# A change to a kernel

A Trainium2 kernel in raw Bass. Each change is traced through the code before it is run; then its result is given, and at the end why.

## The inputs

From the reference program:

~~~python
kernel_name = 'mk_recurrent_d1_jaxref_r8_2ecb94'
~~~

The reference program's inputs, by name, type and shape:

~~~text
L0_attn_hidden_states: float32 [8, 512, 256]
L0_attn_q_a_w: float32 [192, 256]
L0_attn_q_a_ln_w: float32 [192]
L0_attn_q_b_w: float32 [3072, 192]
L0_attn_kv_a_w: float32 [128, 256]
L0_attn_kv_a_ln_w: float32 [64]
L0_attn_kv_b_w: float32 [4096, 64]
L0_attn_o_w: float32 [256, 2048]
L0_ffn_w1: float32 [8, 256, 1024]
L0_ffn_b1: float32 [8, 1024]
L0_ffn_w2: float32 [8, 1024, 256]
L0_ffn_b2: float32 [8, 256]
~~~

## The kernel

This version passes the check below. Parts that the changes do not touch are left out, as marked.

~~~python
from contextlib import ExitStack
import numpy as np
import concourse.bass as bass
from concourse import mybir
FP32 = mybir.dt.float32
FP32R = mybir.dt.float32r
FP16 = mybir.dt.float16
ALU = mybir.AluOpType
ACT = mybir.ActivationFunctionType
P = 128
BATCH, SEQ, DIM = 8, 512, 256
TOKENS = BATCH * SEQ
HEADS, NOPE, ROPE, VDIM = 16, 128, 64, 128
QK = NOPE + ROPE
Q_LORA, KV_LORA = 192, 64
EXPERTS, FF = 8, 1024
CAP = SEQ // EXPERTS
LN_EPS, RMS_EPS = 1e-5, 1e-6
SCALE = QK ** -0.5
ROPE_THETA = 10000.0
TILES = SEQ // P
KD = DIM // P
GROUPS = 4
GH = HEADS // GROUPS
HW = KV_LORA + ROPE
GW = GH * HW
LATENT = Q_LORA + KV_LORA + ROPE
PAIRS = HEADS // 2
UNITS = HEADS * TILES
FT = FF // P
LAG_E, MIX = 1, 13
LAG_H, LAG_L = (4, 5), (6, 7)
MIXED_TURN, PROJECT = 20, 24
LATENT_STEPS, FLIP_STEPS = (5, 13, 21, 29), (19, 27, 35, 39)
LAG_Q = 3
ROPE_STEP, NOPE_STEP, ROTATE_STEP, ADD_STEP = -22, -10, -12, -8
QUERY_H, QUERY_L = -3, -1
TANH_STEP, GATE_STEPS, OUT_STEPS = 44, (46, 50), (17, 18)
BY_TENSOR, BLOCKS = 2, ((0, 3), (3, 6), (6, 10))
BLOCK_STEPS = ((4, 5, 6), (4, 4, 4))
LAST_MIX, LAST_TURN = (2, 3), 5
STORE_HEADS, GATE_HEADS, TOKENS_HEADS, RESIDUAL_HEADS = (5, 6), (7, 8), (10, 11, 12, 13), (14, 15)
P_SCALE = 2.0 ** 12
C_SCALE = 2.0 ** 8
OUT_SCALE = 0.5 / (P_SCALE * C_SCALE)
LW = KV_LORA + 1
NEG = -3.0e38
def fp(ap):
    return ap.bitcast(FP32)
def build(nc, x, q_a_w, q_a_ln, q_b_w, kv_a_w, kv_a_ln, kv_b_w, o_w, w1, b1, w2, b2, cos_t, sin_t, out):
    z_dram = nc.dram_tensor("z_scratch", [TOKENS, DIM], FP32, kind="Internal").ap()
    xt_dram = nc.dram_tensor("xt_scratch", [P, 2, KD, TOKENS], FP32, kind="Internal").ap()
    ctx = ExitStack()
    with ctx:
        def sb(name, shape, dt=FP32, where=ctx):
            return where.enter_context(nc.sbuf_tensor(name, shape, dt))
        bank = [ctx.enter_context(nc.psum_tensor(f"bank{i}", [P, 512], FP32)) for i in range(8)]
        keep = dict(
            ident=sb("ident", [P, P]),
            xs=sb("xs", [P, 2, KD, SEQ], FP32R),
            s_zst=ctx.enter_context(nc.semaphore("z_stored")),
            s_xs=ctx.enter_context(nc.semaphore("tokens_loaded")),
            minus_half=sb("minus_half", [P, TILES]),
            wa_h=sb("wa_h", [P, KD, LATENT], FP32R),
            wa_l=sb("wa_l", [P, KD, LATENT], FP32R),
            wq_h=sb("wq_h", [P, 2, HEADS * HW], FP32R),
            wq_l=sb("wq_l", [P, 2, HEADS * HW], FP32R),
            wo_h=sb("wo_h", [P, PAIRS, DIM], FP32R),
            wo_l=sb("wo_l", [P, PAIRS, DIM], FP32R),
            warm=sb("warm", [P, 1]),
            b1t=sb("b1t", [P, EXPERTS * FT]),
            mask=sb("mask", [P, SEQ]),
            mean_sq=sb("mean_sq", [P, 2, 2]),
            rms=sb("rms", [P, 2, 2]),
        )
        for name in ("rope", "mask_made", "rms_eps_added", "rms_ready", "query_latents_scaled", "keys_normed", "key_products",
                     "latents_scaled", "latents_hi_made", "query_products", "queries_turned", "queries_hi_made",
                     "queries_split", "first_turned", "latents_split", "rope_rows_swapped_even", "rope_rows_swapped_odd"):
            keep["s_" + name] = ctx.enter_context(nc.semaphore(name))
        keep["s_swapped"] = keep["s_rope_rows_swapped_even"], keep["s_rope_rows_swapped_odd"]
        with ExitStack() as early:
            keep.update(
                x_in=sb("x_in", [P, 2, BATCH // 2, DIM], where=early),
                xn=sb("xn", [P, 2, BATCH // 2, DIM], where=early),
                xt_h_even=sb("xt_h_even", [P, KD, P * BATCH], FP32R, early),
                xt_l_even=sb("xt_l_even", [P, KD, P * BATCH], FP32R, early),
                w1_in=sb("w1_in", [P, 2, KD, FF], where=early),
                w2_in=sb("w2_in", [P, FT, DIM], where=early),
                wo_in=sb("wo_in", [P, 2, KD, 2 * VDIM], where=early),
                wqn=sb("wqn", [P, 2, 2, 2 * P], where=early),
                wqr=sb("wqr", [P, 2, 2 * P], where=early),
                wkv=sb("wkv", [P, 2, 2, 2, KV_LORA], where=early),
                wot=sb("wot", [P, 2, DIM], where=early),
                wa_in=sb("wa_in", [P, 3, DIM], where=early),
            )
        keep.update(
            keyt_h=sb("keyt_h", [P, 2, 2, SEQ], FP32R),
            keyt_l=sb("keyt_l", [P, 2, 2, SEQ], FP32R),
            qlt_h=sb("qlt_h", [P, 2, 2, SEQ], FP32R),
            qlt_l=sb("qlt_l", [P, 2, SEQ], FP32R),
            keyt_f=sb("keyt_f", [P, 2, 2, P]),
            cos_turned=sb("cos_turned", [P, SEQ]),
            sin_turned=sb("sin_turned", [P, SEQ]),
            rope_rows=sb("rope_rows", [P, 2, SEQ]),
            rope_swap=sb("rope_swap", [P, 2, SEQ]),
            qt_h=sb("qt_h", [P, 2, 2, SEQ - P], FP32R),
            qt_l=sb("qt_l", [P, 2, 2, SEQ - P], FP32R),
            qt=sb("qt", [P, 2, 2, SEQ]),
            raw=sb("raw", [P, 2, LATENT]),
            q_lat=sb("q_lat", [P, 2, 2 * P]),
            keys=sb("keys", [P, 2, HW + KV_LORA]),
            values=sb("values", [P, 2, KV_LORA]),
            lat=sb("lat", [P, 2 * TILES, 2, LW + 1], FP16),
            cos=sb("cos", [P, TILES, ROPE]),
            sin=sb("sin", [P, TILES, ROPE]),
            turn=sb("turn", [P, 2, ROPE]),
        )
        with ExitStack() as own:
            first = front(nc, own, ctx, bank, keep, x, q_a_w, q_a_ln, q_b_w, kv_a_w, kv_a_ln, kv_b_w, o_w, b1, w1, w2, b2, cos_t,
                          sin_t, xt_dram, z_dram)
        with ExitStack() as own:
            then = attend(nc, own, ctx, bank, keep, xt_dram, z_dram, x, out)
        with nc.Block() as block:
            @block.sync
            def _(sp):
                first["sync"](sp)
                then["sync"](sp)
            @block.gpsimd
            def _(pool):
                first["gpsimd"](pool)
                then["gpsimd"](pool)
            @block.scalar
            def _(act):
                first["scalar"](act)
                then["scalar"](act)
            @block.vector
            def _(dve):
                first["vector"](dve)
                then["vector"](dve)
            @block.tensor
            def _(pe):
                first["tensor"](pe)
                then["tensor"](pe)
def root(pool, keep, copied, done, t):
    rms = keep["rms"][:, t % 2, :]
    pool.wait_ge(*copied)
    pool.tensor_scalar(rms, keep["mean_sq"][:, t % 2, :], RMS_EPS, None, ALU.add).then_inc(keep["s_rms_eps_added"], 1)
    pool.wait_ge(keep["s_rms_eps_added"], done + 1)
    pool.tensor_tensor(rms, rms, keep["minus_half"][:, 0:2], ALU.pow).then_inc(keep["s_rms_ready"], 1)
def scale_queries(engine, keep, done, t):
    raw, q_lat, rms = keep["raw"], keep["q_lat"], keep["rms"][:, t % 2, 0:1]
    engine.wait_ge(keep["s_rms_ready"], done + 1)
    engine.tensor_scalar(q_lat[:, t % 2, 0:Q_LORA], raw[:, t % 2, 0:Q_LORA], rms, None, ALU.mult)
    engine.tensor_scalar(q_lat[:, t % 2, Q_LORA:], raw[:, t % 2, P:Q_LORA], rms, None, ALU.mult) \
        .then_inc(keep["s_query_latents_scaled"], 1)
def normed(engine, keep, done, b, t):
    raw, keys, turn, lat, cos, sin = (keep[n] for n in ("raw", "keys", "turn", "lat", "cos", "sin"))
    rms = keep["rms"][:, t % 2, 1:2]
    engine.wait_ge(keep["s_rms_ready"], done + 1)
    engine.wait_ge(keep["s_latents_hi_made"], done + 1)
    for first in (0, HW):
        engine.tensor_scalar(keys[:, t % 2, first:first + KV_LORA], raw[:, t % 2, Q_LORA:Q_LORA + KV_LORA], rms, None,
                             ALU.mult)
    src = raw[:, t % 2, Q_LORA + KV_LORA:]
    engine.wait_ge(keep["s_keys_normed"], done)
    engine.tensor_tensor(turn[:, 0, :], src, cos[:, t, :], ALU.mult)
    engine.tensor_tensor(turn[:, 1, :].rearrange("p (a f) -> p a f", a=2),
                         src.rearrange("p (a f) -> p a f", a=2)[:, ::-1, :],
                         sin[:, t, :].rearrange("p (a f) -> p a f", a=2), ALU.mult).then_inc(keep["s_key_products"], 1)
    engine.wait_ge(keep["s_key_products"], done + 1)
    engine.tensor_tensor(keys[:, t % 2, KV_LORA:HW], turn[:, 0, :], turn[:, 1, :],
                         ALU.add).then_inc(keep["s_keys_normed"], 1)
    row = b % 2 * TILES + t
    scaled = keep["values"][:, t % 2, :]
    engine.tensor_scalar(scaled, keys[:, t % 2, 0:KV_LORA], C_SCALE, None, ALU.mult).then_inc(keep["s_latents_scaled"], 1)
    engine.wait_ge(keep["s_latents_scaled"], done + 1)
    engine.tensor_copy(lat[:, row, 0, 0:KV_LORA], scaled).then_inc(keep["s_latents_hi_made"], 1)
    engine.wait_ge(keep["s_latents_hi_made"], 1 + done + 1)
    engine.tensor_tensor(lat[:, row, 1, 0:KV_LORA], scaled, lat[:, row, 0, 0:KV_LORA], ALU.subtract) \
        .then_inc(keep["s_latents_split"], 1)
    engine.wait_ge(keep["s_latents_split"], done + 1)
def swap_rope_rows(sp, keep, copied, n, heads=(0, 1)):
    sp.wait_ge(*copied)
    half = ROPE // 2
    for first in (ROPE * hh for hh in heads):
        for a, b in ((first, first + half), (first + half, first)):
            sp.dma_start(keep["rope_swap"][a:a + half, n % 2, :], keep["rope_rows"][b:b + half, n % 2, :]) \
                .then_inc(keep["s_swapped"][n % 2], 16)
def rotate(engine, keep, n):
    rows, swap = keep["rope_rows"][:, n % 2, :], keep["rope_swap"][:, n % 2, :]
    if n >= 2:
        engine.wait_ge(keep["s_queries_split"], 2 * (n - 1))
    engine.wait_ge(keep["s_swapped"][n % 2], 4 * 16 * (n // 2 + 1))
    engine.tensor_tensor(rows, rows, keep["cos_turned"][:, :], ALU.mult)
    engine.tensor_tensor(swap, swap, keep["sin_turned"][:, :], ALU.mult).then_inc(keep["s_query_products"], 1)
def add_rotated(engine, keep, copied, n):
    rows, swap, qt = keep["rope_rows"][:, n % 2, :], keep["rope_swap"][:, n % 2, :], keep["qt"]
    engine.wait_ge(*copied)
    engine.wait_ge(keep["s_query_products"], n + 1)
    if n >= 2:
        engine.wait_ge(keep["s_queries_split"], 2 * (n - 1) + 1)
    engine.tensor_tensor(qt[KV_LORA:, n % 2, 0, :], rows[KV_LORA:], swap[KV_LORA:], ALU.add)         .then_inc(keep["s_first_turned"], 1)
    engine.wait_ge(keep["s_first_turned"], n + 1)
    engine.tensor_tensor(qt[0:ROPE, n % 2, 1, :], rows[0:ROPE], swap[0:ROPE], ALU.add).then_inc(keep["s_queries_turned"], 1)
    engine.wait_ge(keep["s_queries_turned"], n + 1)
def query_hi(act, keep, n, hh):
    act.wait_ge(keep["s_queries_turned"], n + 1)
    act.copy(keep["qt_h"][:, n % 2, hh, :], keep["qt"][:, n % 2, hh, P:]).then_inc(keep["s_queries_hi_made"], 1)
def query_lo(dve, keep, n, hh):
    dve.wait_ge(keep["s_queries_hi_made"], 2 * n + hh + 1)
    dve.tensor_tensor(keep["qt_l"][:, n % 2, hh, :], keep["qt"][:, n % 2, hh, P:], fp(keep["qt_h"][:, n % 2, hh, :]),
                      ALU.subtract).then_inc(keep["s_queries_split"], 1)
def three(pe, ps, a_h, a_l, w_h, w_l, first, last):
    for i, (a, w) in enumerate(((a_h, w_h), (a_h, w_l), (a_l, w_h))):
        ins = pe.matmul(ps, a, w, start=(first and i == 0), stop=(last and i == 2))
    return ins
def latents(pe, keep, ps, x_h, x_l):
    for k in range(KD):
        ins = three(pe, ps[:, 0:LATENT], x_h[k], x_l[k], keep["wa_h"][:, k, :], keep["wa_l"][:, k, :], k == 0,
                    k == KD - 1)
    return ins
def flips(pe, keep, ps, t):
    q_lat, ident = keep["q_lat"], keep["ident"]
    pe.transpose(ps[:, 0:P], q_lat[:, t % 2, 0:P], ident[:, :])
    pe.transpose(ps[:, P:2 * P], q_lat[:, t % 2, P:], ident[:, :])
    pe.transpose(ps[:, 2 * P:3 * P], keep["keys"][:, t % 2, 0:HW], ident[:, :])
    return pe.transpose(ps[:, 3 * P:4 * P], keep["keys"][:, t % 2, KV_LORA:], ident[:, :])
def queries(pe, keep, ps, b, j, which):
    cols = slice((2 * j + which) * P, (2 * j + which + 1) * P)
    wq_h, wq_l = keep["wq_h"], keep["wq_l"]
    qlt_h, qlt_l = keep["qlt_h"][:, b % 2], keep["qlt_l"][:, b % 2, :]
    pairs = ((wq_h[:, 0, cols], qlt_h[:, 0, :]), (wq_l[:, 0, cols], qlt_h[:, 0, :]), (wq_h[:, 0, cols], qlt_l),
             (wq_h[:, 1, cols], qlt_h[:, 1, :]), (wq_l[:, 1, cols], qlt_h[:, 1, :]))
    for i, (w, a) in enumerate(pairs):
        ins = pe.matmul(ps[:, :], w, a, start=(i == 0), stop=(i == len(pairs) - 1))
    return ins
def copy_latents(act, keep, ps, t):
    q_lat, mean_sq = keep["q_lat"], keep["mean_sq"]
    act.copy(keep["raw"][:, t % 2, :], ps[:, 0:LATENT])
    act.activation(q_lat[:, t % 2, 0:Q_LORA], ps[:, 0:Q_LORA], ACT.Square, scale=float(Q_LORA) ** -0.5,
                   accum_out=mean_sq[:, t % 2, 0:1])
    return act.activation(q_lat[:, t % 2, Q_LORA:], ps[:, Q_LORA:Q_LORA + KV_LORA], ACT.Square,
                          scale=float(KV_LORA) ** -0.5, accum_out=mean_sq[:, t % 2, 1:2])
def copy_flips(act, keep, ps, b, t):
    cols = slice(t * P, (t + 1) * P)
    act.copy(keep["qlt_h"][:, b % 2, :, cols], ps[:, 0:2 * P].rearrange("p (a c) -> p a c", a=2))
    keys = ps[:, 2 * P:].rearrange("p (a c) -> p a c", a=2)
    if t == 0:
        act.copy(keep["keyt_f"][:, b % 2, :, :], keys)
    return act.copy(keep["keyt_h"][:, b % 2, :, cols], keys)
def copy_rope(act, keep, ps, n):
    return act.copy(keep["rope_rows"][:, n % 2, :], ps[:, :])
def copy_nope(act, keep, ps, n):
    act.copy(keep["qt"][0:KV_LORA, n % 2, 0, :], ps[0:KV_LORA, :])
    return act.copy(keep["qt"][ROPE:, n % 2, 1, :], ps[ROPE:, :])
def low_flips(dve, keep, ps, b, t):
    cols = slice(t * P, (t + 1) * P)
    qlt_h, keyt_h = keep["qlt_h"][:, b % 2], keep["keyt_h"][:, b % 2, :, cols]
    dve.tensor_tensor(keep["qlt_l"][:, b % 2, cols], ps[:, 0:P], fp(qlt_h[:, 0, cols]), ALU.subtract)
    dve.tensor_tensor(qlt_h[64:P, 1, cols], ps[64:P, P:2 * P], fp(qlt_h[64:P, 1, cols]), ALU.subtract)
    return dve.tensor_tensor(keep["keyt_l"][:, b % 2, :, cols], ps[:, 2 * P:].rearrange("p (a c) -> p a c", a=2),
                             fp(keyt_h), ALU.subtract)
def front(nc, own, ctx, bank, keep, x, q_a_w, q_a_ln, q_b_w, kv_a_w, kv_a_ln, kv_b_w, o_w, b1, w1, w2, b2, cos_t, sin_t,
          xt_dram, z_dram):
    def sb(name, shape, dt=FP32):
        return own.enter_context(nc.sbuf_tensor(name, shape, dt))
    def sem(name):
        return ctx.enter_context(nc.semaphore(name))
    ident, minus_half, xs, s_xs, s_zst = (keep[n] for n in ("ident", "minus_half", "xs", "s_xs", "s_zst"))
    HALVES = 2
    UNIT = BATCH // HALVES
    NORMS = TILES * HALVES
    QUARTER = P * BATCH
    PW = 2 * HW
    x_in, xn, w1_in, w2_in, wo_in = (keep[n] for n in ("x_in", "xn", "w1_in", "w2_in", "wo_in"))
    wqn, wqr, wkv, wot, wa_in = (keep[n] for n in ("wqn", "wqr", "wkv", "wot", "wa_in"))
    stats = sb("stats", [P, 2, UNIT, 6])
    mean_var = sb("mean_var", [P, 2, UNIT, 2])
    rstd = sb("rstd", [P, 2, UNIT])
    xt_h = keep["xt_h_even"], sb("xt_h_odd", [P, KD, QUARTER], FP32R)
    xt_l = keep["xt_l_even"], sb("xt_l_odd", [P, KD, QUARTER], FP32R)
    q_ln = sb("q_ln", [P, 2])
    kv_ln = sb("kv_ln", [P, KV_LORA])
    b2_in = sb("b2_in", [P, 2, DIM])
    w1_h, w1_l = sb("w1_h", [P, KD, FF], FP32R), sb("w1_l", [P, KD, FF], FP32R)
    w2_h, w2_l = sb("w2_h", [P, FT, DIM], FP32R), sb("w2_l", [P, FT, DIM], FP32R)
    gelu = sb("gelu", [P, 2, CAP * BATCH])
    act_h = sb("act_h", [P, 3, CAP * BATCH], FP32R)
    act_l = sb("act_l", [P, 3, CAP * BATCH], FP32R)
    z = sb("z", [P, TILES, DIM])
    b1_in = z[0:EXPERTS * FT, 0, 0:P]
    up, down = bank[0:3], bank[3:5]
    WORK = (5, 6, 7)
    LAG = 2
    GAINS, PAIR_LOADS = 4, 16 * 8
    s_x = [sem("x_loaded_even"), sem("x_loaded_odd")]
    s_pair = [sem("pair_weights_loaded_even"), sem("pair_weights_loaded_odd")]
    s_gains = sem("gains_loaded")
    s_bias = sem("bias_loaded")
# ... lines 300 to 325 left out
    BY_SCALAR = ("turn", "bias", "latent", "table", "rope", "nope")
    STEPS = EXPERTS * FT
    jobs = [("norm", (q, k)) for q in range(HALVES) for k in range(KD)] + [("bias", 0)]
    FIRST = len(jobs)
# ... lines 330 to 339 left out
    PARTS_AT = 61
    ROTATE_AT = {59: 0, 61: 1}
# ... lines 342 to 351 left out
    def left(n):
        return (s_work_hi, n + 1) if jobs[n][0] in BY_SCALAR else (s_work_free, freed[n])
    def norm_steps(first):
        return {2 * FT * (q // HALVES - 1) + first + q % HALVES: q for q in range(HALVES, NORMS)}
    STATS_AT, ROOT_AT, NORM_AT = norm_steps(3), norm_steps(4), norm_steps(5)
    GAIN_AT = {step_of["query", p] - 3: p for p in range(PAIRS)}
# ... lines 358 to 361 left out
    def w1_split(s):
        e, k = divmod(s - W1_SPLIT, FT)
        return (e + 1, k) if 0 <= e < EXPERTS - 1 else None
    def w2_splits(s):
        e, i = divmod(s - W2_SPLIT, FT)
        return (e + 1, (2 * i, 2 * i + 1)) if 0 <= i < FT // 2 and 0 <= e < EXPERTS - 1 else (0, ())
    def quarter(q):
        return q // HALVES % 2
    def unit_cols(q):
        return slice(q % HALVES * UNIT * P, (q % HALVES + 1) * UNIT * P)
# ... lines 372 to 379 left out
    def sync(sp):
        def load_x(q):
            if q >= 2:
                sp.wait_ge(s_xn, q - 1)
            sp.dma_start(x_in[:, q % 2], x_rows[:, q // HALVES, q % HALVES * UNIT:(q % HALVES + 1) * UNIT]) \
                .then_inc(s_x[q % 2], 16)
        def load_pair(p):
            if p >= 2:
                sp.wait_ge(s_work, number["output", p - 2] + 1)
            odd, heads = p % 2, slice(2 * p, 2 * p + 2)
            sp.dma_start(wo_in[:, odd], o_rows[:, :, p * 2 * VDIM:(p + 1) * 2 * VDIM]).then_inc(s_pair[odd], 16)
            for to, cols in ((slice(0, Q_LORA), slice(0, Q_LORA)), (slice(Q_LORA, 2 * P), slice(P, Q_LORA))):
                sp.dma_start(wqn[:, odd, :, to], q_b_rows[0:NOPE, heads, cols]).then_inc(s_pair[odd], 16)
                for hh in range(2):
                    sp.dma_start(wqr[hh * ROPE:(hh + 1) * ROPE, odd, to], q_b_rows[NOPE:QK, 2 * p + 1 - hh, cols]) \
                        .then_inc(s_pair[odd], 16)
            sp.dma_start(wkv[:, odd], kv_b_rows[:, heads]).then_inc(s_pair[odd], 16)
        def load_w1(e):
            if e >= 2:
                sp.wait_ge(s_w1s, FT * (e - 1))
            sp.dma_start(w1_in[:, e % 2], w1_rows[:, e]).then_inc(s_w1[e % 2], 16)
        def load_w2(e):
            if e >= 1:
                sp.wait_ge(s_w2s, FT * e)
            sp.dma_start(w2_in[:, :, :], w2_rows[:, e]).then_inc(s_w2, 16)
        def load_b2(e):
            if e >= 2:
                sp.wait_ge(s_z, HALVES * (e - 1))
            sp.dma_start(b2_in[:, e % 2, :], b2[e, :].unsqueeze(0).to_broadcast([P, DIM])) \
                .then_inc(s_b2[e % 2], 16)
        def store_tokens(t):
            sp.wait_ge(*left(number["norm", (HALVES * t + HALVES - 1, KD - 1)]))
            for part, xt in enumerate((xt_h, xt_l)):
                for k in range(KD):
                    sp.dma_start(xt_cols[:, part, k, t], fp(xt[t % 2][:, k]).rearrange("p (b c) -> p b c", c=P)) \
                        .then_inc(s_xt[t % 2], 16)
        def load_first_tokens():
            sp.wait_ge(s_xt[0], 16 * 2 * KD * 2)
            sp.wait_ge(s_xt[1], 16 * 2 * KD)
            for part in range(2):
                sp.dma_start(fp(xs[:, part, :, 0:SEQ - P]), xt_dram[:, part, :, 0:SEQ - P]).then_inc(s_xs, 16)
        def store_z(e):
            sp.wait_ge(s_z, 2 * (e + 1))
            for o in range(2):
                sp.dma_start(z_rows[o][:, e], z[o * CAP:(o + 1) * CAP, :, :]).then_inc(s_zst, 16)
# ... lines 425 to 437 left out
        for e in range(EXPERTS):
# ... lines 439 to 454 left out
            if e == EXPERTS - 2:
                sp.wait_ge(s_w1s, FT * (EXPERTS - 1))
                for i, table in enumerate((cos_t, sin_t)):
                    rows = keep["rope_rows"][:, i, :].rearrange("p (t h f) -> p t h f", t=TILES, h=2)
                    for hh in range(2):
                        sp.dma_start(rows[:, :, hh, :], table.rearrange("(t p) f -> p t f", p=P)).then_inc(s_tables, 16)
            if e == EXPERTS - 1:
                swap_rope_rows(sp, keep, (s_work_hi, number["rope", 0] + 1), 0)
# ... lines 463 to 465 left out
                for part in range(2):
                    for k in range(KD):
                        sp.dma_start(fp(xs[:, part, k, :]), xt_dram[:, part, k, SEQ:2 * SEQ]).then_inc(s_xs, 16)
                sp.wait_ge(s_w1s, FT * EXPERTS)
                swap_rope_rows(sp, keep, (s_work_hi, number["rope", 1] + 1), 1)
# ... lines 471 to 481 left out
    def gpsimd(pool):
        def root_of_variance(q):
            pool.wait_ge(s_var, q + 1)
            pool.tensor_scalar(rstd[:, q % 2], mean_var[:, q % 2, :, 1], LN_EPS, None, ALU.add).then_inc(s_eps, 1)
            pool.wait_ge(s_eps, q + 1)
            pool.tensor_tensor(rstd[:, q % 2], rstd[:, q % 2], minus_half[:, 0:UNIT], ALU.pow).then_inc(s_rstd, 1)
        def gain(p):
            pool.wait_ge(s_gains, 16 * GAINS)
            pool.wait_ge(s_pair[p % 2], PAIR_LOADS * (p // 2 + 1))
            w = wkv[:, p % 2].rearrange("p h v r -> p (h v) r")
            pool.tensor_tensor(w, w, kv_ln[:, :].unsqueeze(1).to_broadcast([P, 4, KV_LORA]),
                               ALU.mult).then_inc(s_gain, 1)
        def split_w1(e, k):
            pool.wait_ge(s_w1h, FT * e + k + 1)
            cols = slice(k * P, (k + 1) * P)
            pool.tensor_tensor(w1_l[:, :, cols], w1_in[:, e % 2, :, cols], fp(w1_h[:, :, cols]), ALU.subtract) \
                .then_inc(s_w1s, 1)
# ... lines 499 to 509 left out
        pool.wait_ge(s_mask, 1)
        pool.affine_select(out=mask[:, SEQ - P:], in_=mask[:, SEQ - P:], compare_op=ALU.is_ge, fill=NEG, base=0,
                           pattern=[[-1, P]], channel_multiplier=1).then_inc(s_mask, 1)
        pool.sem_inc(keep["s_latents_hi_made"], 1)
# ... lines 514 to 533 left out
    def scalar(act):
# ... lines 535 to 547 left out
        def split_w1(e, k):
            act.wait_ge(s_w1[e % 2], 16 * (e // 2 + 1))
            cols = slice(k * P, (k + 1) * P)
            act.copy(w1_h[:, :, cols], w1_in[:, e % 2, :, cols]).then_inc(s_w1h, 1)
        def split_w2(e, k):
            act.wait_ge(s_w2, 16 * (e + 1))
            if e > 0:
                act.wait_ge(s_down, FT * (e - 1) + k + 1)
            act.copy(w2_h[:, k, :], w2_in[:, k, :]).then_inc(s_w2h, 1)
        def take(n):
            kind, at = jobs[n]
            ps = bank[home_of[n]]
            act.wait_ge(s_work, n + 1)
            if kind == "norm":
                q, k = at
                if q % HALVES == 0 and k == 0 and q // HALVES >= 2:
                    act.wait_ge(s_xt[q // HALVES % 2], 16 * 2 * KD)
                ins = act.copy(xt_h[quarter(q)][:, k, unit_cols(q)], ps[:, :])
            elif kind == "turn":
                ins = act.copy(wot[:, :, :], ps[:, :].rearrange("p (h n) -> p h n", h=2))
            elif kind == "query":
                act.wait_ge(s_gains, 16 * GAINS)
# ... lines 570 to 574 left out
            elif kind == "down":
                ins = act.copy(keep["wa_h"][:, at, :], ps[:, 0:LATENT])
            elif kind == "latent":
                ins = copy_latents(act, keep, ps, at)
# ... lines 579 to 581 left out
            elif kind == "table":
                act.wait_ge(s_xt[0], 16 * 2 * KD * 2)
                act.wait_ge(s_w1s, FT * (EXPERTS - 1))
                ins = act.copy(keep["sin_turned" if at else "cos_turned"][:, :], ps[:, :])
            elif kind == "rope":
                ins = copy_rope(act, keep, ps, at)
# ... lines 588 to 590 left out
            else:
                ins = act.copy(keep["b1t"][:, :], ps[:, 0:EXPERTS * FT])
            ins.then_inc(s_work_hi, 1)
        act.wait_ge(s_const, 3)
# ... lines 595 to 623 left out
        def statistics(q):
            dve.wait_ge(s_x[q % 2], 16 * (q // 2 + 1))
            for b in range(UNIT):
                ins = dve.bn_stats(stats[:, q % 2, b, :], x_in[:, q % 2, b, :])
            ins.then_inc(s_stats, 1)
            dve.wait_ge(s_stats, q + 1)
            for b in range(UNIT):
                ins = dve.bn_aggr(mean_var[:, q % 2, b, :], stats[:, q % 2, b, :])
            ins.then_inc(s_var, 1)
        def normalise(q):
            if q >= 2:
                dve.wait_ge(s_work, number["norm", (q - 2, KD - 1)] + 1)
            dve.wait_ge(s_var, q + 1)
            dve.wait_ge(s_rstd, q + 1)
            for b in range(UNIT):
                ins = dve.tensor_scalar(xn[:, q % 2, b, :], x_in[:, q % 2, b, :], mean_var[:, q % 2, b, 0:1],
                                        rstd[:, q % 2, b:b + 1], ALU.subtract, ALU.mult)
            ins.then_inc(s_xn, 1)
# ... lines 642 to 665 left out
        def split_w2(e, k):
            dve.wait_ge(s_w2h, FT * e + k + 1)
            dve.tensor_tensor(w2_l[:, k, :], w2_in[:, k, :], fp(w2_h[:, k, :]), ALU.subtract).then_inc(s_w2s, 1)
# ... lines 669 to 718 left out
    def tensor(pe):
        def make(n):
# ... lines 721 to 766 left out
            elif kind == "table":
                pe.wait_ge(s_tables, 4 * 16)
                for t in range(TILES):
                    cols = slice(t * P, (t + 1) * P)
                    ins = pe.transpose(ps[:, cols], keep["rope_rows"][:, at, cols], ident[:, :])
            elif kind in ("rope", "nope"):
                pe.wait_ge(*left(number["flip", TILES - 1]))
                ins = queries(pe, keep, ps, 0, at, kind == "nope")
            elif kind == "down":
                pe.wait_ge(s_small, 16 * 4)
                for i, rows in enumerate((P, P, ROPE)):
                    ins = pe.transpose(ps[:, i * P:i * P + rows], wa_in[0:rows, i, at * P:(at + 1) * P],
                                       ident[0:rows, 0:rows])
            else:
                pe.wait_ge(s_bias, 16)
# ... lines 782 to 791 left out
                    if k == 0 and e % 2 == 0 and e > 0:
                        pe.wait_ge(*left(number["norm", (HALVES * (e // 2) + HALVES - 1, KD - 1)]))
                    pe.wait_ge(s_w1s, s + 1)
                    if s >= 3:
                        pe.wait_ge(s_gelu, s - 2)
                    ps = up[s % 3][:, :].rearrange("p (b c) -> p b c", c=CAP)
                    parts = [xt[e // 2 % 2].rearrange("p k (b c) -> p k b c", c=P)[:, :, :, e % 2 * CAP:
                                                                                       (e % 2 + 1) * CAP]
                             for xt in (xt_h, xt_l)]
                    n = 0
                    for d in range(KD):
                        for w, xx in ((w1_h, parts[0]), (w1_l, parts[0]), (w1_h, parts[1])):
                            ins = pe.matmul(ps, w[:, d, k * P:(k + 1) * P], xx[:, d], start=(n == 0),
                                            stop=(n == 3 * KD - 1))
                            n += 1
                    ins.then_inc(s_up, 1)
                    for n in at_step[s]:
                        make(n)
                if k >= LAG:
                    j = k - LAG
                    pe.wait_ge(s_act, FT * e + j + 1)
                    pe.wait_ge(s_w2s, FT * e + j + 1)
                    if j == 0 and e > 0:
                        pe.wait_ge(s_z, 2 * e)
                    for t in range(TILES):
                        ps = down[t // 2][:, t % 2 * DIM:(t % 2 + 1) * DIM]
                        cols = slice(t * P, (t + 1) * P)
                        for i, (a, w) in enumerate(((act_h, w2_h), (act_h, w2_l), (act_l, w2_h))):
                            ins = pe.matmul(ps, a[:, (FT * e + j) % 3, cols], w[:, j, :],
                                            start=(j == 0 and i == 0 and t % 2 == 0),
                                            stop=(j == FT - 1 and i == 2 and t % 2 == 1))
                    ins.then_inc(s_down, 1)
    return dict(sync=sync, gpsimd=gpsimd, scalar=scalar, vector=vector, tensor=tensor)
def attend(nc, own, ctx, bank, keep, xt_dram, z_dram, x, out):
    def sb(name, shape, dt=FP32):
        return own.enter_context(nc.sbuf_tensor(name, shape, dt))
    def sem(name):
        return ctx.enter_context(nc.semaphore("attention_" + name))
    ident, xs, s_xs = keep["ident"], keep["xs"], keep["s_xs"]
    SPAN = sum(range(1, TILES + 1))
    START = [sum(range(1, t + 1)) for t in range(TILES)]
    PARTS = slice(0, START[TILES - 1] * P), slice(START[TILES - 1] * P, SPAN * P)
    mask = keep["mask"]
    lat = keep["lat"]
    keyt_h, keyt_l, keyt_f = keep["keyt_h"], keep["keyt_l"], keep["keyt_f"]
    qt_h, qt_l, qt = keep["qt_h"], keep["qt_l"], keep["qt"]
    neg_max = sb("neg_max", [P, 4])
    probs = sb("probs", [P, 2, SPAN * P])
    inv_sums = sb("inv_sums", [P, 4, TILES])
    split = sb("split", [P, 2, 2, SPAN * P], FP16)
    turned = sb("turned", [P, 4, 2 * SPAN, P], FP16)
    mixed = sb("mixed", [P, 2, TILES, 2 * KV_LORA])
    mt_h = sb("mt_h", [P, 2, SEQ], FP32R)
    mt_l = sb("mt_l", [P, 2, SEQ], FP32R)
    gate = sb("gate", [P, TILES, DIM])
    aside = sb("aside", [P, TILES, DIM])
    score_bank, out_bank, mix_bank = bank[0:2], bank[2:4], bank[4]
    WORK = (5, 6, 7)
    s_gate = sem("gate_loaded")
    s_tanh = sem("tanh_ready")
    s_gated = sem("gate_ready")
    s_residual = sem("residual_loaded")
    s_projected = sem("output_projected")
    s_out = sem("output_gated_and_bank_free")
    s_result = sem("result_ready")
    s_last = sem("last_half_ready")
    s_stored = sem("result_stored")
    s_scores = sem("score_bank_ready")
    s_scores_free = sem("score_bank_free")
    s_probs = sem("probs_ready")
    s_hi = sem("probs_hi_made")
    s_lo = sem("probs_lo_made")
    s_hi_turned = [sem("probs_hi_turned_even"), sem("probs_hi_turned_odd")]
    s_lo_turned = [sem("probs_lo_turned_even"), sem("probs_lo_turned_odd")]
    s_mix = sem("head_mixed")
    s_inv = sem("inverse_sums_ready")
    s_mix_free = sem("mix_bank_free")
    s_work = sem("work_bank_ready")
    s_work_hi = sem("work_bank_copied_by_scalar")
    s_work_free = sem("work_bank_free")
    BY_SCALAR = ("latent", "rope", "nope")
    jobs = []
    timed = []
    for b in range(BATCH):
        for j in range(PAIRS):
            if b > 0 or j > 1:
                first = UNITS * b + 2 * TILES * j
                timed += [(max(first + ROPE_STEP, 0), ("rope", b, j)), (first + NOPE_STEP, ("nope", b, j))]
        if b > 0:
            timed += [(UNITS * (b - 1) + s, ("latent", b, t)) for t, s in enumerate(LATENT_STEPS)]
            timed += [(UNITS * (b - 1) + s, ("flip", b, t)) for t, s in enumerate(FLIP_STEPS)]
        timed += [(UNITS * b + 2 * TILES * j + MIXED_TURN, ("mixedT", b, j)) for j in range(PAIRS)
                  if (b, j) != (BATCH - 1, PAIRS - 1)]
    HEAD_COUNT = BATCH * HEADS
    BY_DMA = HEAD_COUNT - BY_TENSOR
# ... lines 887 to 890 left out
    STEPS = UNITS * BATCH + OUT_STEPS[-1] + 1
# ... lines 892 to 899 left out
    def left(n):
        return (s_work_hi, n + 1) if jobs[n][0] in BY_SCALAR else (s_work_free, freed[n])
    def head_of(s, first):
        h, rest = divmod(s - first, TILES)
        return divmod(h, 2) if rest == 0 and 2 <= h < HEAD_COUNT else None
    def pair_at(s, first):
        n, rest = divmod(s - first, 2 * TILES)
        return n if rest == 0 and 2 <= n < BATCH * PAIRS else None
    def keys_of(t):
        return (t + 1) * P
    def home(t):
        return slice(START[t] * P, START[t + 1] * P if t + 1 < TILES else SPAN * P)
    def head_at(s, first):
        h = (s - first) // TILES
        return h if (s - first) % TILES == 0 and 0 <= h < HEAD_COUNT else None
    def mixing_at(s):
        h = head_at(s, MIX)
        if h is not None and h < BY_DMA:
            return h
        return BY_DMA + LAST_MIX.index(s - UNITS * BATCH) if s - UNITS * BATCH in LAST_MIX else None
    def mix_home(h):
        return mix_bank if h < BY_DMA else score_bank[h - BY_DMA]
    def project_at(s):
        n = (s - PROJECT) // (2 * TILES)
        return divmod(n, PAIRS) if (s - PROJECT) % (2 * TILES) == 0 and 0 <= n < BATCH * PAIRS else None
    def sync(sp):
        for half in range(2):
            sp.sem_inc(s_hi_turned[half], 16)
            sp.sem_inc(s_lo_turned[half], 16)
        def load_tokens(b, piece):
            sp.wait_ge(s_work, number["latent", b - 1, TILES - 1] + 1)
            part, k = divmod(piece, KD)
            sp.dma_start(fp(xs[:, part, k, :]), xt_dram[:, part, k, b * SEQ:(b + 1) * SEQ]).then_inc(s_xs, 16)
        def half_rows(of, b, half):
            first = b * SEQ + half * SEQ // 2
            return of[first:first + SEQ // 2, :].rearrange("(t p) d -> p t d", p=P)
        def swap(n, heads=(0, 1)):
            if n < BATCH * PAIRS:
                swap_rope_rows(sp, keep, (s_work_hi, number["rope", n // PAIRS, n % PAIRS] + 1), n, heads)
        sp.wait_ge(keep["s_zst"], 32 * EXPERTS)
        for n in (2, 3):
            swap(n)
        for b in range(BATCH):
            for h in range(HEADS):
                n = HEADS * b + h
                if n < BY_DMA:
# ... lines 946 to 949 left out
                    if n % 2 == 0 and n >= 2:
                        swap(n // 2 + 3, (1,))
                    sp.wait_ge(s_lo, 4 + 2 * (n + 1))
                    sp.dma_start_transpose(turned[:, h % 4, SPAN:2 * SPAN, :], split[:, h % 2, 1, :]) \
                        .then_inc(s_lo_turned[h % 2], 16)
                    if n % 2 == 1:
                        swap((n + 7) // 2, (0,))
                if h in STORE_HEADS and b > 0:
                    half = STORE_HEADS.index(h)
# ... lines 959 to 966 left out
                if h in TOKENS_HEADS and b + 2 < BATCH:
                    load_tokens(b + 2, TOKENS_HEADS.index(h))
                if h in RESIDUAL_HEADS:
                    half = RESIDUAL_HEADS.index(h)
                    sp.wait_ge(s_gated, 2 * (b + 1))
                    sp.dma_start(aside[:, 2 * half:2 * half + 2, :], half_rows(x, b, half)) \
                        .then_inc(s_residual, 16)
        for half in range(2):
            sp.wait_ge(*((s_last, 1) if half else (s_result, 2 * BATCH - 1)))
            sp.dma_start(half_rows(out, BATCH - 1, half), gate[:, 2 * half:2 * half + 2, :]).then_inc(s_stored, 16)
        sp.wait_ge(s_xs, 32 + 64 * (BATCH - 1))
        sp.wait_ge(s_stored, 32 * BATCH)
    def gpsimd(pool):
        for s in range(STEPS):
            n = pair_at(s, ROTATE_STEP)
            if n is not None:
                rotate(pool, keep, n)
            n = pair_at(s, ADD_STEP)
            if n is not None:
                add_rotated(pool, keep, (s_work_hi, number["nope", n // PAIRS, n % PAIRS] + 1), n)
            for n in at_step[s]:
                kind, b, at = jobs[n]
                if kind == "latent":
                    root(pool, keep, (s_work_hi, n + 1), TILES * b + at, at)
                    if b >= 2:
                        pool.wait_ge(s_mix, 4 + HEADS * (b - 1))
                    normed(pool, keep, TILES * b + at, b, at)
            b = s // UNITS
            if s % UNITS in OUT_STEPS and b > 0 and s < STEPS - 1:
                half = OUT_STEPS.index(s % UNITS)
                pool.wait_ge(s_residual, 32 * b)
                pool.wait_ge(s_out, 2 * b + half + 1)
                rows = slice(2 * half, 2 * half + 2)
                pool.tensor_tensor(gate[:, rows, :], gate[:, rows, :], aside[:, rows, :],
                                   ALU.add).then_inc(s_result, 1)
                pool.wait_ge(s_result, 2 * (b - 1) + half + 1)
    def scalar(act):
        def take(n):
            kind, b, at = jobs[n]
            ps = bank[home_of[n]]
            act.wait_ge(s_work, n + 1)
            if kind == "latent":
                ins = copy_latents(act, keep, ps, at)
            elif kind == "flip":
                ins = copy_flips(act, keep, ps, b, at)
            elif kind == "rope":
                pair = PAIRS * b + at
                act.wait_ge(keep["s_queries_turned"], pair - 1)
                ins = copy_rope(act, keep, ps, pair)
            elif kind == "nope":
                pair = PAIRS * b + at
                act.wait_ge(keep["s_queries_split"], 2 * (pair - 1))
                act.wait_ge(s_scores, TILES * (2 * (pair - 2) + 1) + 1)
                ins = copy_nope(act, keep, ps, pair)
            elif kind == "probsT":
                h, (lo, hi) = b, BLOCKS[at]
                act.wait_ge(s_mix, h + 1)
                ins = act.activation(turned[:, h % 4, lo:hi, :],
                                     ps[:, 0:(hi - lo) * P].rearrange("p (a c) -> p a c", c=P), ACT.Copy,
                                     scale=P_SCALE)
            else:
                ins = act.copy(mt_h[:, at % 2, :], ps[:, :])
            ins.then_inc(s_work_hi, 1)
        act.activation(keep["warm"][:, :], keep["minus_half"][:, 0:1], ACT.Exp)
        for s in range(STEPS):
            u = s - LAG_E
            if 0 <= u < UNITS * BATCH:
                h, t = u // TILES, u % TILES
                act.wait_ge(s_scores_free, 2 + u + 1)
                span = probs[:, h % 2, home(t)]
                act.activation(span, span, ACT.Exp, scale=-1.0, bias=neg_max[:, t:t + 1]).then_inc(s_probs, 1)
            for n in at_step[s]:
                take(n)
            if head_of(s, QUERY_H):
                n, hh = head_of(s, QUERY_H)
                if n >= 2:
                    act.wait_ge(s_scores, TILES * (2 * (n - 2) + hh + 1))
                query_hi(act, keep, n, hh)
            for part, cols in enumerate(PARTS):
                h = head_at(s, LAG_H[part])
                if h is not None and h < BY_DMA:
                    act.wait_ge(s_probs, 4 + TILES * h + TILES - 1 + part)
                    act.wait_ge(s_hi_turned[h % 2], 16 * (h // 2 + 1))
                    act.activation(split[:, h % 2, 0, cols], probs[:, h % 2, cols], ACT.Copy, scale=P_SCALE) \
                        .then_inc(s_hi, 1)
            if s % UNITS == TANH_STEP:
                act.wait_ge(s_gate, 32 * (s // UNITS + 1))
                act.activation(aside[:, :, :], gate[:, :, :], ACT.Tanh, scale=0.5).then_inc(s_tanh, 1)
    def vector(dve):
        def take(n):
            kind, b, at = jobs[n]
            ps = bank[home_of[n]]
            dve.wait_ge(s_work_hi, n + 1)
            if kind == "flip":
                ins = low_flips(dve, keep, ps, b, at)
# ... lines 1062 to 1074 left out
        for s in range(STEPS):
            if s < UNITS * BATCH:
                h, t = s // TILES, s % TILES
                N = keys_of(t)
# ... lines 1079 to 1081 left out
                dve.wait_ge(s_probs, s + 1)
                dve.tensor_tensor_reduce(out=probs[:, h % 2, home(t)], in0=score_bank[s % 2][:, 0:N],
                                         in1=mask[:, SEQ - N:SEQ], scale=-SCALE, scalar=-NEG,
                                         op0=ALU.add, op1=ALU.min, accum_out=neg_max[:, t:t + 1]) \
                    .then_inc(s_scores_free, 1)
# ... lines 1087 to 1096 left out
            if h is not None:
# ... lines 1098 to 1100 left out
                dve.wait_ge(s_inv, h + 1)
                pair, half = h // 2 % 2, h % 2
                dve.tensor_tensor(mixed[:, pair, :, half * KV_LORA:(half + 1) * KV_LORA],
                                  heads[:, :, 0:KV_LORA],
                                  inv_sums[:, h % 4, :].unsqueeze(2).to_broadcast([P, TILES, KV_LORA]),
                                  ALU.mult).then_inc(s_mix_free, 1)
            if head_of(s, QUERY_L):
                query_lo(dve, keep, *head_of(s, QUERY_L))
            for part, cols in enumerate(PARTS):
                h = head_at(s, LAG_L[part])
# ... lines 1111 to 1115 left out
            if s % UNITS in GATE_STEPS:
                half = GATE_STEPS.index(s % UNITS)
                dve.wait_ge(s_tanh, s // UNITS + 1)
                rows = slice(2 * half, 2 * half + 2)
                dve.scalar_tensor_tensor(gate[:, rows, :], aside[:, rows, :], 1.0, gate[:, rows, :], ALU.add,
                                         ALU.mult).then_inc(s_gated, 1)
            if s % UNITS in OUT_STEPS and s >= UNITS:
                b, half = s // UNITS, OUT_STEPS.index(s % UNITS)
                dve.wait_ge(s_projected, 2 * (b - 1) + half + 1)
                dve.wait_ge(s_gated, 2 * b)
                rows = slice(2 * half, 2 * half + 2)
                dve.tensor_tensor(gate[:, rows, :], out_bank[half][:, :].rearrange("p (t d) -> p t d", d=DIM),
                                  gate[:, rows, :], ALU.mult).then_inc(s_out, 1)
                if (b, half) == (BATCH, 1):
                    dve.wait_ge(s_out, 2 * b + half + 1)
                    dve.wait_ge(s_residual, 32 * b)
                    dve.tensor_tensor(gate[:, rows, :], gate[:, rows, :], aside[:, rows, :], ALU.add) \
                        .then_inc(s_last, 1)
    def tensor(pe):
# ... lines 1135 to 1163 left out
        for s in range(STEPS):
            if s < UNITS * BATCH:
                b, h, t = s // UNITS, s // TILES % HEADS, s % TILES
                n, hh = s // (2 * TILES), h % 2
                if t == 0:
                    pe.wait_ge(keep["s_queries_turned"], n + 1)
                elif t == 1:
                    pe.wait_ge(keep["s_queries_split"], 2 * n + hh + 1)
                pe.wait_ge(s_scores_free, s + 1)
                N = keys_of(t)
                rows = slice((t - 1) * P, t * P)
                if t == 0:
                    ins = pe.matmul(score_bank[s % 2][:, 0:P], qt[:, n % 2, hh, 0:P], keyt_f[:, b % 2, hh, :],
                                    start=True, stop=True)
                else:
                    ins = three(pe, score_bank[s % 2][:, 0:N], qt_h[:, n % 2, hh, rows], qt_l[:, n % 2, hh, rows],
                                keyt_h[:, b % 2, hh, 0:N], keyt_l[:, b % 2, hh, 0:N], True, True)
                ins.then_inc(s_scores, 1)
# ... lines 1182 to 1221 left out
_INS = ["L0_attn_hidden_states", "L0_attn_q_a_w", "L0_attn_q_a_ln_w", "L0_attn_q_b_w", "L0_attn_kv_a_w",
        "L0_attn_kv_a_ln_w", "L0_attn_kv_b_w", "L0_attn_o_w", "L0_ffn_w1", "L0_ffn_b1", "L0_ffn_w2", "L0_ffn_b2"]
def rope_tables():
    f32 = np.float32
    inv_freq = f32(1.0) / f32(ROPE_THETA) ** (np.arange(0, ROPE, 2, dtype=f32) / f32(ROPE))
    angle = np.outer(np.arange(SEQ, dtype=f32), inv_freq.astype(f32)).astype(f32)
    cos, sin = np.cos(angle), np.sin(angle)
    return (np.concatenate([cos, cos], axis=-1).astype(f32), np.concatenate([-sin, sin], axis=-1).astype(f32))
def kernel(**inputs):
# ... lines 1231 to 1236 left out
    args = [nc.dram_tensor(f"in_{n}", a.shape, mybir.dt.from_np(a.dtype), kind="ExternalInput").ap()
            for n, a in arrays.items()]
    out = nc.dram_tensor("out", (TOKENS, DIM), FP32, kind="ExternalOutput").ap()
    build(nc, *args, out)
    r = run_bass_kernel_spmd(nc, [{f"in_{n}": a for n, a in arrays.items()}], core_ids=[0])
    return r.results[0]["out"].reshape(BATCH, SEQ, DIM)
~~~

## The check

Each version is built for the chip and then run in the instruction-level simulator with its race detector on. The run must end, and the outputs must be finite and agree with the reference within bounds. A version can fail by a data race, a semaphore race, a deadlock, NaN or inf, wrong values, a read of memory that it has not written, or a refusal by the build. The simulator fills memory that was never written with NaN and refuses most reads of bytes that still belong to an earlier tile.

## Change 1, to the kernel above

~~~diff
--- before.py
+++ after.py
@@ -31,10 +31,10 @@
 LAG_E, MIX = 1, 13
 LAG_H, LAG_L = (4, 5), (6, 7)
 MIXED_TURN, PROJECT = 20, 24
-LATENT_STEPS, FLIP_STEPS = (5, 13, 21, 29), (19, 27, 35, 39)
+LATENT_STEPS, FLIP_STEPS = (9, 15, 21, 27), (19, 27, 35, 39)
 LAG_Q = 3
 ROPE_STEP, NOPE_STEP, ROTATE_STEP, ADD_STEP = -22, -10, -12, -8
-QUERY_H, QUERY_L = -3, -1
+QUERY_H, QUERY_L = -4, -2
 TANH_STEP, GATE_STEPS, OUT_STEPS = 44, (46, 50), (17, 18)
 BY_TENSOR, BLOCKS = 2, ((0, 3), (3, 6), (6, 10))
 BLOCK_STEPS = ((4, 5, 6), (4, 4, 4))
@@ -179,22 +179,27 @@
     engine.tensor_tensor(lat[:, row, 1, 0:KV_LORA], scaled, lat[:, row, 0, 0:KV_LORA], ALU.subtract) \
         .then_inc(keep["s_latents_split"], 1)
     engine.wait_ge(keep["s_latents_split"], done + 1)
+def rope_home(keep, n):
+    if n % 3 == 2:
+        return keep["third_rows"][:, 0, :], keep["third_rows"][:, 1, :]
+    return keep["rope_rows"][:, n % 3, :], keep["rope_swap"][:, n % 3, :]
 def swap_rope_rows(sp, keep, copied, n, heads=(0, 1)):
     sp.wait_ge(*copied)
     half = ROPE // 2
+    rows, swap = rope_home(keep, n)
     for first in (ROPE * hh for hh in heads):
         for a, b in ((first, first + half), (first + half, first)):
-            sp.dma_start(keep["rope_swap"][a:a + half, n % 2, :], keep["rope_rows"][b:b + half, n % 2, :]) \
+            sp.dma_start(swap[a:a + half], rows[b:b + half]) \
                 .then_inc(keep["s_swapped"][n % 2], 16)
 def rotate(engine, keep, n):
-    rows, swap = keep["rope_rows"][:, n % 2, :], keep["rope_swap"][:, n % 2, :]
+    rows, swap = rope_home(keep, n)
     if n >= 2:
         engine.wait_ge(keep["s_queries_split"], 2 * (n - 1))
     engine.wait_ge(keep["s_swapped"][n % 2], 4 * 16 * (n // 2 + 1))
     engine.tensor_tensor(rows, rows, keep["cos_turned"][:, :], ALU.mult)
     engine.tensor_tensor(swap, swap, keep["sin_turned"][:, :], ALU.mult).then_inc(keep["s_query_products"], 1)
 def add_rotated(engine, keep, copied, n):
-    rows, swap, qt = keep["rope_rows"][:, n % 2, :], keep["rope_swap"][:, n % 2, :], keep["qt"]
+    (rows, swap), qt = rope_home(keep, n), keep["qt"]
     engine.wait_ge(*copied)
     engine.wait_ge(keep["s_query_products"], n + 1)
     if n >= 2:
@@ -249,7 +254,7 @@
         act.copy(keep["keyt_f"][:, b % 2, :, :], keys)
     return act.copy(keep["keyt_h"][:, b % 2, :, cols], keys)
 def copy_rope(act, keep, ps, n):
-    return act.copy(keep["rope_rows"][:, n % 2, :], ps[:, :])
+    return act.copy(rope_home(keep, n)[0], ps[:, :])
 def copy_nope(act, keep, ps, n):
     act.copy(keep["qt"][0:KV_LORA, n % 2, 0, :], ps[0:KV_LORA, :])
     return act.copy(keep["qt"][ROPE:, n % 2, 1, :], ps[ROPE:, :])
@@ -836,6 +841,7 @@
     keyt_h, keyt_l, keyt_f = keep["keyt_h"], keep["keyt_l"], keep["keyt_f"]
     qt_h, qt_l, qt = keep["qt_h"], keep["qt_l"], keep["qt"]
     neg_max = sb("neg_max", [P, 4])
+    keep["third_rows"] = sb("third_rows", [P, 2, SEQ])
     probs = sb("probs", [P, 2, SPAN * P])
     inv_sums = sb("inv_sums", [P, 4, TILES])
     split = sb("split", [P, 2, 2, SPAN * P], FP16)
@@ -1011,7 +1017,8 @@
                 ins = copy_flips(act, keep, ps, b, at)
             elif kind == "rope":
                 pair = PAIRS * b + at
-                act.wait_ge(keep["s_queries_turned"], pair - 1)
+                if pair > 2:
+                    act.wait_ge(keep["s_queries_turned"], pair - 2)
                 ins = copy_rope(act, keep, ps, pair)
             elif kind == "nope":
                 pair = PAIRS * b + at
~~~

### Trace

1. The diff in order.
 - `LATENT_STEPS` goes from (5, 13, 21, 29) to (9, 15, 21, 27). It moves latent jobs, which touch `raw`, `q_lat`, `keys`, `mean_sq` and a work bank.
 - `QUERY_H, QUERY_L` go from -3, -1 to -4, -2. They place the `qt_h` and `qt_l` writes.
 - `rope_home` gives pair n one of three rows/swap buffers by n % 3. `swap_rope_rows`, `rotate`, `add_rotated` and `copy_rope` use it. `s_swapped` stays indexed by n % 2.
 - `third_rows` [P, 2, SEQ] FP32 (4096 B) is allocated in `attend` after `neg_max`.
 - The rope take now waits for `s_queries_turned` >= pair - 2, and pair 2 has no such wait.

2. Name and shape. `front` handles pairs 0 and 1 only, so `rope_home` never asks for `third_rows` before `attend` sets it. `[:, i, :]` is [P, 512], and `swap[a:a + half]` slices 32 partitions as before. All accesses are SBUF ones by ScalarE, GpSimd or DMA, which is legal.

3. Space. `third_rows` lies in a region that front's own tensors used. Front's own tensors come to 72232 B: stats 192, mean_var 64, rstd 32, xt odd 2 x 8192, q_ln 8, kv_ln 256, b2_in 2048, w1 and w2 4 x 8192, gelu 4096, act 2 x 6144, z 4096. Attend's own were 61520 B and become 65616 B. The peak does not move, and 65616 stays below z at 68160. The shift of 4096 keeps the 32-byte residue of `split` and `turned`, which the transposing DMA needs.

4. Does the shift create new overlaps? `turned` now ends at 45152 and reaches `w2_l`. `mt_h` reaches `gelu`, `gate` lies on `act_h`, and `aside` on act_h/act_l. PE finishes its front program before any attend score. ScalarE and VectorE work on heads follows those scores, and the SP queue passes `sp.wait_ge(keep["s_zst"], 32 * EXPERTS)`, which implies every down product. These overlaps are ordered.

5. `third_rows` occupies bytes 32 to 4128, over stats, mean_var, rstd and the start of `xt_h_odd` (288 to 8480). ScalarE writes it at step 0, for rope pair 2. The PE reads of xt odd precede the attend matmuls. Another reader is the store DMA of token tile 3, counted by the second round of `s_xt[1]`. The printed front lines make ScalarE wait for both rounds of `s_xt[0]`. A wait that covers the second round of `s_xt[1]` would be among left-out lines, such as 463 to 465, before batch 1 is loaded into `xs`. The removed wait (turned >= 1) named pair 0 only. This stays a possible hole.

6. Reuse of the three buffers. Rope 3 writes home 0, last used by pair 0, and waits turned >= 1, which is add(0) finished. Rope 4 waits 2, so add(1). Rope 5 waits 3, so add(2). A middle pair n waits n - 2, which is add(n - 3) finished. The last pair, 63, waits 61, which is add(60) finished. The second add ends in `s_queries_turned`, and the first is waited on before it, so both reads of rows and swap are over. Data reuse is closed.

7. Can swap(n) meet the wait of rotate(n - 2) on the shared parity semaphore? The old rope wait needed add(n - 2) finished and forbade this. The new wait alone does not. The Trainium skill's DMA page warns that two DMAs in flight on one semaphore can fill each other's count, so another order is needed.

8. In the loop, SP issues swap(n, (1,)) at head 2n - 6, after the high transpose of that head, whose wait is in lines 946 to 949. ScalarE makes that head's high part 0 at step 4(2n - 6) + 4 = 8n - 20. `query_hi(n - 2, 0)` sits at 8(n - 2) - 4 = 8n - 20, printed before the split in the same step, and it waits for turned >= n - 1. That means add(n - 2), hence rotate(n - 2), is finished. For n = 4: head 2, step 12, query_hi(2, 0) at 12. With the evident `s_hi` wait, the steady state is ordered.

9. The prologue issues swap(2) and swap(3) before the loop. Rotate(0) is covered by turned >= 1, which rope 3 waits for and score 0 needs. For swap(3) against rotate(1), the printed rope wait covers only add(0). The front places rotate(1) at step 61, on an engine in left-out lines. If that engine is VectorE, its later work on z and `s_zst` orders it before swap(3). The printed lines do not decide it.

10. The query shifts. query_hi(n, 0) at 8n - 4 follows nope at 8n - 10 and Pool's add at 8n - 8. Its score wait is for pair n - 2, steps up to 8n - 13. query_lo at 8n - 2 follows query_hi at 8n - 4. Nope n waits split 2(n - 1), which comes from query_lo(n - 2, 1) at 8n - 14, earlier than 8n - 10. No cycle appears.

11. Latents. `raw`, `q_lat` and `keys` have two slots. Latent 2 (step 21) follows flip 0 (19), as before. Latent 3 now stands at step 27, the same step as flip 1. If latent 3 came first, `copy_latents` would overwrite `q_lat[:, 1]` before flip 1 transposes it. The order of equal steps is set in left-out lines 887 to 899. Entries are `(step, (kind, b, at))`, and a plain sort puts "flip" before "latent". Ties existed already (mixedT at 13, 21, 29 with latents), but none where the order mattered like this.

12. With flip 1 first, PE transposes before it makes latent 3. `s_work >= n + 1` on ScalarE then implies those reads are over, since the Trainium skill says matmuls complete in program order. GpSimd's later writes of `keys` follow through `s_work_hi`. The `s_mix` wait of latents with b >= 2 is only relaxed by latent 0 moving from step 5 to 9.

13. No fault is certain on the printed lines. The open points rank as follows: the tie at step 27, the store of xt odd under `third_rows`, and swap(3) against rotate(1). The riskiest new access is swap(n) sharing a parity semaphore with swap(n - 2); `query_hi`'s `act.wait_ge(keep["s_queries_turned"], n + 1)` ahead of the split closes it in the loop. The forecast leans narrowly to a pass.

Verdict before the run: it passes the check (chance of passing: 54 in 100).

### Result

The version failed with a semaphore race.

~~~text
SemaphoreRace: SP (I-281) increments semaphore 117:rope_rows_swapped_even from 128 to 144 and is not ordered after Pool (I-1703)'s wait for it >= 128, which can be met by SP (I-261) (incremented it to 80), SP (I-262) (incremented it to 96), SP (I-263) (incremented it to 112), SP (I-264) (incremented it to 128) and also by SP (I-262) (incremented it to 96), SP (I-263) (incremented it to 112), SP (I-264) (incremented it to 128) and this update: on hardware the wait may pass after either.
~~~

## Trying a fix

Pool's wait for 128 is `rotate` of pair 2: 4 * 16 * (2 // 2 + 1). SP I-261 to I-264 are the prologue's swap(2), 80 to 128. I-281, 128 to 144, is the first DMA of swap(4, (0,)), which SP issues at head 1 through `swap((n + 7) // 2, (0,))`. Step 8 looked only at the other half, at head 2. Head 1's low part is due at step 11, before `query_hi` of pair 2 at step 12. Rope 4 now waits only for `s_queries_turned` >= 2, so add(1); the old `pair - 1` covered add(2). Changing it to `pair - 2` over parity semaphores set off the race. The count must follow the buffer, n % 3: rope n then orders rotate(n - 3) before swap(n), in prologue and loop alike, without restoring the old wait.

~~~diff
--- before.py
+++ after.py
@@ -76,7 +76,9 @@
         for name in ("rope", "mask_made", "rms_eps_added", "rms_ready", "query_latents_scaled", "keys_normed", "key_products",
                      "latents_scaled", "latents_hi_made", "query_products", "queries_turned", "queries_hi_made",
-                     "queries_split", "first_turned", "latents_split", "rope_rows_swapped_even", "rope_rows_swapped_odd"):
+                     "queries_split", "first_turned", "latents_split", "rope_rows_swapped_even", "rope_rows_swapped_odd",
+                     "rope_rows_swapped_third"):
             keep["s_" + name] = ctx.enter_context(nc.semaphore(name))
-        keep["s_swapped"] = keep["s_rope_rows_swapped_even"], keep["s_rope_rows_swapped_odd"]
+        keep["s_swapped"] = (keep["s_rope_rows_swapped_even"], keep["s_rope_rows_swapped_odd"],
+                             keep["s_rope_rows_swapped_third"])
         with ExitStack() as early:
             keep.update(
@@ -191,10 +193,10 @@
         for a, b in ((first, first + half), (first + half, first)):
             sp.dma_start(swap[a:a + half], rows[b:b + half]) \
-                .then_inc(keep["s_swapped"][n % 2], 16)
+                .then_inc(keep["s_swapped"][n % 3], 16)
 def rotate(engine, keep, n):
     rows, swap = rope_home(keep, n)
     if n >= 2:
         engine.wait_ge(keep["s_queries_split"], 2 * (n - 1))
-    engine.wait_ge(keep["s_swapped"][n % 2], 4 * 16 * (n // 2 + 1))
+    engine.wait_ge(keep["s_swapped"][n % 3], 4 * 16 * (n // 3 + 1))
     engine.tensor_tensor(rows, rows, keep["cos_turned"][:, :], ALU.mult)
     engine.tensor_tensor(swap, swap, keep["sin_turned"][:, :], ALU.mult).then_inc(keep["s_query_products"], 1)
~~~

Each semaphore now receives 64 per pair in the order n, n + 3, and swap(n + 3) follows rope n + 3, which waits for add(n) and hence rotate(n). Pairs 0 and 1 keep their semaphores and counts. One more semaphore is needed, likely within the 256 on the core, of which some are reserved. Still hidden may be the tie of latent 3 with flip 1 at step 27, whose order likely comes from a plain sort, and the store under `third_rows`. A pass is favoured. Chance of passing: 77 in 100.

The patched version failed with a data race.

~~~text
RaceCondition: Single-core race (core 0)
WRITE(q_lat) without proper synchronization with prior op READ(q_lat) which is PE instruction #1662, but this WRITE is only synchronized with PE instructions through #1661.
Prior Instruction I-13240 :  PE Matmult wait:S[keys_normed]>=6 out=[dt.float32@bank7_set:[[512, 128], [1, 128]]] in=[dt.float32@ident_set:[[128, 128], [1, 128]], dt.float32@q_lat_set+256:[[512, 128], [1, 128]]] start_tensor_calc=True stop_tensor_calc=True is_transpose=True tile_size=(128, 128) tile_position=(0, 0) 
Current Instruction I-3880 : ACT Activation out=[dt.float32@q_lat_set+256:[[512, 128], [1, 192]], dt.float32@mean_sq_set+2:[[4, 128], [1, 1]]] in=[dt.float32@bank6_set:[[512, 128], [1, 192]], 0, 0.07216878364870322, 0] func=ActivationFunctionType.Square 
~~~

### A second try, on top of the first

The first fault is gone: the run now ends on a data race that it hid. PE I-13240 is flip 1 of batch 1: it reads `q_lat` at +256, slot 1, after `keys_normed` >= 6, two past batch 0's four. ACT I-3880 is the first `Square` of `copy_latents` in latent 3: 192 columns of slot 1, with `mean_sq` +2. It is ordered after PE #1661 only, while the read is #1662, so the likely order at step 27 is latent 3, then flip 1. Step 11 named this danger; step 12 assumed the other order. The last entry of `LATENT_STEPS`, 29 to 27, made the tie. Latent 3 must come after flip 1; 29 puts its PE job behind those transposes, so `s_work` covers them. The other new steps stay.

~~~diff
--- before.py
+++ after.py
@@ -32,5 +32,5 @@
 LAG_H, LAG_L = (4, 5), (6, 7)
 MIXED_TURN, PROJECT = 20, 24
-LATENT_STEPS, FLIP_STEPS = (9, 15, 21, 27), (19, 27, 35, 39)
+LATENT_STEPS, FLIP_STEPS = (9, 15, 21, 29), (19, 27, 35, 39)
 LAG_Q = 3
 ROPE_STEP, NOPE_STEP, ROTATE_STEP, ADD_STEP = -22, -10, -12, -8
~~~

PE now transposes flip 1 at step 27 and makes latent 3 at 29, so ScalarE's `s_work` wait covers the read of slot 1. Latent 2 at 21 already follows flip 0 at 19. Step 28 would tie with a mixedT job, due at 20 plus multiples of 8; 29 is the kernel's own value. Latents 0 to 2 passed in batch 1. The remaining risk is in later batches, whose steps repeat, and in the work-bank order; a pass is expected. Chance of passing: 88 in 100.

The patched version passed the check.

The pass confirms the per-home `s_swapped` counts and latent 3 after flip 1; no chip was tried. The patch cures both faults. It gives up the new step 27, so latent 3 returns to 29, and adds a semaphore; the third buffer, the loosened rope wait and the query steps stay. The plain sort that the forecast and the first try supposed was a guess at left-out lines, and the second run shows latent 3 made before flip 1.

## Why change 1 failed

The first rule, for DMAs that raise one semaphore: an increment that a wait does not count has to be ordered after that wait, or after the increments that the wait counted. The message shows I-281 after neither, and the Trainium skill's DMA page agrees: two DMAs in flight on one semaphore can fill each other's count. Before the change the rope wait `pair - 1` put the previous user of a parity semaphore first. A chip could let `rotate(2)` read `third_rows` before a swap has landed, so it is exposed too (not run).

The second rule is for two slots: the latent job that rewrites a `q_lat` slot has to follow, on PE, the flip that reads it, because ScalarE's `s_work` wait covers only PE work up to that latent. Steps 27 and 29 kept this before.

The trace in hindsight. Step 8 went wrong. It followed only `swap(n, (1,))` at head 2n - 6 and closed with "the steady state is ordered", although half 0 goes out one head earlier. Step 7 had asked the right question, and step 13 repeated the false closure.

Step 9's doubt about swap(3) against rotate(1) is gone in the patched version, where swap(3) shares with swap(0) and rope 3 waits for pair 0. Step 9 was also wrong to cover rotate(0) by rope 3's wait: in the failing version the swap that shares its semaphore is swap(2), which waits for rope 2's copy, and that copy no longer waits for `s_queries_turned`. Whether score 0 comes first on PE is in left-out lines. In the patched version swap(2) has its own semaphore.

Step 11's tie at step 27 was a real fault, hidden behind the first. Step 12 built on flip 1 coming first, and the second run shows the other order. Ordering by step alone would give it, since `timed` lists latents before flips, but the sorting lines are left out. Step 11 was wrong about ties of mixedT with latents: `MIXED_TURN` is 20, so mixedT jobs stand at steps 20, 28, 36 and so on, never at 13, 21 or 29, and in `attend` no latent shared a step with a printed job before.

Step 5's overlap of `third_rows` stays in the patched version and passed the simulator. The byte totals of step 3 recount correctly.

To carry over. When a buffer rotation deepens and a reuse wait is loosened with it, check that each counting DMA semaphore rotates at the same depth, or that some other order still puts each later increment after the wait or after the increments that the wait counts. Trace the earliest issue site of each DMA group, including groups issued in halves. When a step moves onto another job's step, do not assume the order of the tie.
